# A change to a kernel

A Trainium2 kernel in Tile. Each change is traced through the code before it is run; then its result is given, and at the end why.

## The reference

~~~python
import numpy as np
import jax
import jax.numpy as jnp
def _softmax(x, axis=-1):
    return jax.nn.softmax(x, axis=axis)
def _gelu(x):
    return jax.nn.gelu(x, approximate=True)
def _silu(x):
    return jax.nn.silu(x)
def _sigmoid(x):
    return jax.nn.sigmoid(x)
def _layernorm(x, axis=-1, eps=1e-05):
    m = jnp.mean(x, axis=axis, keepdims=True)
    v = jnp.var(x, axis=axis, keepdims=True)
    return (x - m) / jnp.sqrt(v + eps)
def _scatter_add(tgt, idx, src, axis=0):
    return tgt.at[idx].add(src)
def _segment_sum(src, seg, n):
    return jax.ops.segment_sum(src, seg, n)
kernel_name = 'mk_adaln_ffn_d1_seqx_r2_a35757'
def setup_inputs(seed: int=0):
    np.random.seed(seed)
    _w = jnp.asarray
    def _rec_inputs():
        import jax
        import jax.numpy as jnp
        _rk = jax.random.key(seed)
        x = 0.5 + 0.2887 * jax.random.normal(jax.random.fold_in(_rk, 1), (8, 1024, 512), jnp.float32)
        _lenS = 1024 - jax.random.randint(jax.random.fold_in(_rk, 7), (8,), 0, max(1, 1024 // 4) + 1, jnp.int32)
        _lenS2 = 1024 - jax.random.randint(jax.random.fold_in(_rk, 8), (8,), 0, max(1, 1024 // 4) + 1, jnp.int32)
        condB_zX = jax.random.uniform(jax.random.fold_in(_rk, 11), (8,), jnp.float32, 0.0, 0.983423)
        condB_zY = jax.random.uniform(jax.random.fold_in(_rk, 12), (8,), jnp.float32, 0.0, 0.979075)
        condB_zR = jax.random.uniform(jax.random.fold_in(_rk, 13), (8,), jnp.float32, 0.0, 0.9968)
        return (x, condB_zX, condB_zY, condB_zR)
    x, condB_zX, condB_zY, condB_zR = _rec_inputs()
    def _L0_cond_setup():
        import jax, jax.numpy as jnp
        import numpy as np
        key = jax.random.key(seed)
        k1, k2, k3, k4 = jax.random.split(key, 4)
        B, H, W = (64, 512, 512)
        return {'y': jax.random.uniform(k1, (B, H, W), dtype=jnp.float32), 'zX': jax.random.uniform(k2, (B, 1), dtype=jnp.float32), 'zY': jax.random.uniform(k3, (B, 1), dtype=jnp.float32), 'zR': jax.random.uniform(k4, (B, 1), dtype=jnp.float32), 'dx': 1, 'dy': 1}
    _L0_cond_all = _L0_cond_setup()
    _L0_cond_in = {k: v for k, v in _L0_cond_all.items() if k in ()}
    del _L0_cond_all
    def _L0_ffn_setup():
        import jax, jax.numpy as jnp
        import numpy as np
        LORA_DIM = 16
        LORA_TOKEN_INDEX = 1
        B, S, D, H = (4, 1024, 512, 2048)
        key = jax.random.key(seed)
        ks = jax.random.split(key, 6)
        x = jax.random.normal(ks[0], (B, S, D), dtype=jnp.float32)
        W1 = jax.random.normal(ks[1], (H, D), dtype=jnp.float32) * 0.02
        b1 = jnp.zeros((H,), dtype=jnp.float32)
        W2 = jax.random.normal(ks[2], (D, H), dtype=jnp.float32) * 0.02
        b2 = jnp.zeros((D,), dtype=jnp.float32)
        scale = jnp.asarray(0.001, dtype=jnp.float32)
        return {'x': x, 'W1': W1, 'b1': b1, 'W2': W2, 'b2': b2, 'scale': scale}
    _L0_ffn_all = _L0_ffn_setup()
    _L0_ffn_in = {k: v for k, v in _L0_ffn_all.items() if k in ('W1', 'b1', 'W2', 'b2', 'scale')}
    del _L0_ffn_all
    return {'x': x, 'condB_zX': condB_zX, 'condB_zY': condB_zY, 'condB_zR': condB_zR, 'L0_ffn_W1': _L0_ffn_in['W1'], 'L0_ffn_b1': _L0_ffn_in['b1'], 'L0_ffn_W2': _L0_ffn_in['W2'], 'L0_ffn_b2': _L0_ffn_in['b2'], 'L0_ffn_scale': _L0_ffn_in['scale']}
def reference(x, condB_zX, condB_zY, condB_zR, L0_ffn_W1, L0_ffn_b1, L0_ffn_W2, L0_ffn_b2, L0_ffn_scale):
    import jax
    import jax.numpy as jnp
    def _L0_cond_ref(y, zX, zY, zR, dx, dy):
        import jax, jax.numpy as jnp
        import numpy as np
        yp_x = jnp.pad(y, ((0, 0), (0, 0), (1, 1)), mode='reflect')
        lap_x = (yp_x[:, :, :-2] - 2.0 * y + yp_x[:, :, 2:]) / (dx * dx)
        yp_y = jnp.pad(y, ((0, 0), (1, 1), (0, 0)), mode='reflect')
        lap_y = (yp_y[:, :-2, :] - 2.0 * y + yp_y[:, 2:, :]) / (dy * dy)
        du_dt = zX[:, :, None] * lap_x + zY[:, :, None] * lap_y + zR[:, :, None] * y * (1.0 - y)
        return du_dt
    def _L0_ffn_ref(x, W1, b1, W2, b2, scale):
        import jax, jax.numpy as jnp
        import numpy as np
        LORA_DIM = 16
        LORA_TOKEN_INDEX = 1
        B, S, D, H = (4, 1024, 512, 2048)
        Bx, Sx, Dx = x.shape
        Hx = W1.shape[0]
        lt = jax.lax.dynamic_slice_in_dim(x, LORA_TOKEN_INDEX, LORA_DIM, axis=1)
        even = lt[:, ::2, :]
        odd = lt[:, 1::2, :]
        m1 = (even[:, :4, :, None] * odd[:, :4, None, :]).reshape(Bx, Hx, Dx)
        m2 = (even[:, 4:, :, None] * odd[:, 4:, None, :]).reshape(Bx, Dx, Hx)
        h = jnp.einsum('bsd,hd->bsh', x, W1) + scale * jnp.einsum('bsd,bhd->bsh', x, m1) + b1
        h = jax.nn.gelu(h, approximate=False)
        out = jnp.einsum('bsh,oh->bso', h, W2) + scale * jnp.einsum('bsh,boh->bso', h, m2) + b2
        return out
    x = x + _L0_ffn_ref(_L0_cond_ref(x, condB_zX[:, None], condB_zY[:, None], condB_zR[:, None], 1, 1), L0_ffn_W1, L0_ffn_b1, L0_ffn_W2, L0_ffn_b2, L0_ffn_scale)
    return x
_drawn_inputs = setup_inputs
def setup_inputs(seed=0):
    import zlib
    import numpy as np
    out = dict(_drawn_inputs(seed))
    spreads = {'L0_ffn_b1': (0.0, 0.1), 'L0_ffn_b2': (0.0, 0.1)}
    factors = {'condB_zR': 3.461}
    for name, (base, spread) in spreads.items():
        noise = np.random.default_rng([zlib.crc32(name.encode()), seed]).standard_normal(out[name].shape)
        drawn = base * np.exp(spread * noise) if base else spread * noise
        out[name] = jnp.asarray(drawn.astype(out[name].dtype))
    for name, factor in factors.items():
        out[name] = (out[name] * factor).astype(out[name].dtype)
    return out
~~~

## The kernel

This version passes the check below.

~~~python
from contextlib import ExitStack
import concourse.bass as bass
import concourse.tile as tile
from concourse import mybir
from concourse._compat import with_exitstack
F32 = mybir.dt.float32
F32R = mybir.dt.float32r
AF = mybir.ActivationFunctionType
ALU = mybir.AluOpType
@with_exitstack
def kernel_body(
    ctx: ExitStack,
    tc: tile.TileContext,
    x: bass.AP,
    zx: bass.AP,
    zy: bass.AP,
    zr: bass.AP,
    w1: bass.AP,
    b1: bass.AP,
    w2: bass.AP,
    b2: bass.AP,
    scale: bass.AP,
    out: bass.AP,
):
    nc = tc.nc
    P = 128
    NB, S, D = x.shape
    H = w1.shape[0]
    NQ = H // D
    NT = 8 * NQ
    LA = 2
    const = ctx.enter_context(tc.tile_pool(name="const", bufs=1))
    xin = ctx.enter_context(tc.tile_pool(name="xin", bufs=1))
    tmp = ctx.enter_context(tc.tile_pool(name="tmp", bufs=6))
    stg = ctx.enter_context(tc.tile_pool(name="stg", bufs=5))
    ytp = ctx.enter_context(tc.tile_pool(name="ytp", bufs=2))
    ring = ctx.enter_context(tc.tile_pool(name="ring", bufs=4))
    gp = ctx.enter_context(tc.tile_pool(name="gp", bufs=3))
    ep = ctx.enter_context(tc.tile_pool(name="ep", bufs=2))
    accp = ctx.enter_context(tc.tile_pool(name="accp", bufs=2))
    ps_h = ctx.enter_context(tc.tile_pool(name="ps_h", bufs=4, space=bass.MemoryType.PSUM))
    ps_o = ctx.enter_context(tc.tile_pool(name="ps_o", bufs=1, space=bass.MemoryType.PSUM))
    w1b = const.tile([P, 4, NQ, 4, P], F32, name="w1b")
    w2b = const.tile([P, NQ, 4, D], F32, name="w2b")
    b2bc = const.tile([P, D], F32, name="b2bc")
    b1t = const.tile([P, 32], F32, name="b1t")
    zxs = const.tile([P, NB], F32, name="zxs")
    zys = const.tile([P, NB], F32, name="zys")
    zrs = const.tile([P, NB], F32, name="zrs")
    nzr = const.tile([P, NB], F32, name="nzr")
    k0s = const.tile([P, NB], F32, name="k0s")
    scl = const.tile([P, 1], F32, name="scl")
    xt = x.tensor
    ot = out.tensor
    def bcast(ap, n):
        return bass.AP(ap.tensor, 0, [[0, P], [1, n]])
    xtiles = {}
    def load_x(b, blk):
        X = xin.tile([P, 18, 130], F32, name="X")
        xtiles[b, blk] = X
        for g in range(4):
            c0 = 1 if g == 0 else 0
            c1 = 129 if g == 3 else 130
            col = 128 * g - 1 + c0
            lo, hi = 32 * g, 32 * g + 32
            row = S * b + 512 * blk - 1
            def src(r, npart, nrow, s0=0):
                off = (row + 16 * s0 + r) * D + col
                return bass.AP(xt, off, [[16 * D, npart], [D, nrow], [1, c1 - c0]])
            if b == 0 and blk == 0:
                nc.sync.dma_start(X[lo:hi, 1:18, c0:c1], src(1, 32, 17))
                nc.sync.dma_start(X[lo + 1 : hi, 0:1, c0:c1], src(0, 31, 1, 1))
            elif b == NB - 1 and blk == 1:
                nc.sync.dma_start(X[lo:hi, 0:17, c0:c1], src(0, 32, 17))
                nc.sync.dma_start(X[lo : hi - 1, 17:18, c0:c1], src(17, 31, 1))
            else:
                nc.sync.dma_start(X[lo:hi, :, c0:c1], src(0, 32, 18))
            if blk == 0:
                nc.gpsimd.tensor_copy(X[lo : lo + 1, 0, c0:c1], X[lo : lo + 1, 2, c0:c1])
            else:
                nc.sync.dma_start(
                    X[hi - 1 : hi, 17:18, c0:c1],
                    bass.AP(xt, (S * b + S - 2) * D + col, [[D, 1], [D, 1], [1, c1 - c0]]),
                )
        nc.gpsimd.tensor_copy(X[0:32, :, 0:1], X[0:32, :, 2:3])
        nc.gpsimd.tensor_copy(X[96:128, :, 129:130], X[96:128, :, 127:128])
    acc = {}
    def load_acc(b, blk):
        A = accp.tile([P, 4, D], F32, name="A")
        acc[b, blk] = A
        for jl in range(4):
            nc.sync.dma_start(
                A[32 * jl : 32 * jl + 32, :, :],
                bass.AP(xt, (S * b + 512 * blk + jl) * D, [[16 * D, 32], [4 * D, 4], [1, D]]),
            )
        for n in range(4):
            nc.gpsimd.tensor_tensor(A[:, n, :], A[:, n, :], b2bc, ALU.add)
    def store_acc(b, blk):
        A = acc.pop((b, blk))
        for jl in range(4):
            nc.sync.dma_start(
                bass.AP(ot, (S * b + 512 * blk + jl) * D, [[16 * D, 32], [4 * D, 4], [1, D]]),
                A[32 * jl : 32 * jl + 32, :, :],
            )
    def prep_w(q):
        A = accp.tile([P, 16, P], F32, name="A")
        B = accp.tile([P, 16, P], F32, name="A")
        for g in range(4):
            gs_ = slice(32 * g, 32 * g + 32)
            nc.sync.dma_start(
                A[gs_], bass.AP(w1.tensor, q * D * D + P * g, [[D, 32], [32 * D, 16], [1, P]])
            )
        for g in range(4):
            gs_ = slice(32 * g, 32 * g + 32)
            nc.sync.dma_start(
                B[gs_], bass.AP(w2.tensor, q * D + P * g, [[H, 32], [32 * H, 16], [1, P]])
            )
        for k in range(4):
            nc.vector.transpose(
                w1b[:, :, q, :, 32 * k : 32 * k + 32].rearrange("p d h c -> p h d c"),
                A[:, 4 * k : 4 * k + 4, :].rearrange("p h (d c) -> p h d c", d=4),
            )
        for k in range(4):
            nc.vector.transpose(
                w2b[:, q, :, P * k : P * k + P].rearrange("p f (k s) -> p k f s", k=4),
                B[:, 4 * k : 4 * k + 4, :].rearrange("p k (f c) -> p k f c", f=4),
            )
    stash = {}
    osc = {}
    stage = {}
    def chunk(b, blk, n):
        X = xtiles[b, blk]
        r = 4 * n + 1
        xc = X[:, r : r + 4, 1:129]
        ta = tmp.tile([P, 4, P], F32, name="t")
        tb = tmp.tile([P, 4, P], F32, name="t")
        tcc = tmp.tile([P, 4, P], F32, name="t")
        y = tmp.tile([P, 4, P], F32, name="t")
        nc.scalar.activation(
            tcc, xc, AF.Identity, bias=k0s[:, b : b + 1], scale=nzr[:, b : b + 1]
        )
        nc.vector.tensor_tensor(ta, X[:, r : r + 4, 0:128], X[:, r : r + 4, 2:130], ALU.add)
        nc.vector.tensor_tensor(
            tb, X[:, r - 1 : r + 3, 1:129], X[:, r + 1 : r + 5, 1:129], ALU.add
        )
        nc.vector.tensor_tensor(tcc, tcc, xc, ALU.mult)
        nc.vector.scalar_tensor_tensor(ta, ta, zxs[:, b : b + 1], tcc, ALU.mult, ALU.add)
        nc.vector.scalar_tensor_tensor(y, tb, zys[:, b : b + 1], ta, ALU.mult, ALU.add)
        st = stg.tile([P, 4, P], F32, name="st")
        stage[b, blk, n] = st
        nc.vector.transpose(
            st.rearrange("p f (j s) -> p j f s", j=4), y.rearrange("p j (f c) -> p j f c", f=4)
        )
        if blk == 0:
            if n == 0:
                stash[b] = ep.tile([P, 8, P], F32, name="stash")
                osc[b] = ep.tile([P, 4, 8], F32, name="osc")
            nc.scalar.activation(
                stash[b][:, 2 * n : 2 * n + 2, :], y[:, 1:4:2, :], AF.Copy, scale=scl[:, 0:1]
            )
            o = osc[b]
            if n == 0:
                nc.scalar.copy(o[:, :, 0:1], st[:, :, 64:65])
                nc.scalar.copy(o[:, :, 7:8], st[:, :, 1:2])
            else:
                nc.scalar.copy(o[:, :, 2 * n - 1 : 2 * n + 1], st[:, :, 0:65:64])
    yt = {}
    def split_y(b, blk, n):
        if n == 0:
            yt[b, blk] = (
                ytp.tile([P, 4, 512], F32R, name="yhi"),
                ytp.tile([P, 4, 512], F32R, name="ylo"),
            )
        yh, yl = yt[b, blk]
        st = stage.pop((b, blk, n))
        cs = slice(128 * n, 128 * n + 128)
        nc.scalar.copy(yh[:, :, cs], st)
        nc.vector.tensor_tensor(yl[:, :, cs], st, yh[:, :, cs].bitcast(F32), ALU.subtract)
    evs = {}
    def bcast_e(b, q):
        e1 = ep.tile([P, 4, P], F32, name="e1")
        e2 = ep.tile([P, 4, P], F32, name="e2")
        evs[b, q] = (e1, e2)
        sv = stash[b]
        for g in range(4):
            cs = slice(32 * g, 32 * g + 32)
            nc.gpsimd.partition_broadcast(
                e1[:, :, cs], sv[32 * g : 32 * g + 1, q, :].rearrange("p (f c) -> p f c", f=4)
            )
            nc.gpsimd.partition_broadcast(e2[:, :, cs], sv[32 * g : 32 * g + 1, 4:8, q::4])
    w1e = {}
    w2e = {}
    def split_w(name, eff):
        hi = ring.tile([P, 4, P], F32R, name=name + "h")
        lo = ring.tile([P, 4, P], F32R, name=name + "l")
        nc.scalar.copy(hi, eff)
        nc.vector.tensor_tensor(lo, eff, hi.bitcast(F32), ALU.subtract)
        return hi, lo
    def fold1(b, q, f):
        e1 = evs[b, q][0]
        o = osc[b]
        eff = tmp.tile([P, 4, P], F32, name="t")
        for fd in range(4):
            nc.vector.scalar_tensor_tensor(
                eff[:, fd, :], e1[:, f, :], o[:, fd, q : q + 1], w1b[:, fd, q, f, :],
                ALU.mult, ALU.add,
            )
        w1e[b, q, f] = split_w("w1", eff)
    def fold2(b, q, f):
        e2 = evs[b, q][1]
        o = osc[b]
        eff = tmp.tile([P, 4, P], F32, name="t")
        for t in range(4):
            nc.vector.scalar_tensor_tensor(
                eff[:, t, :], e2[:, t, :], o[:, f, 4 + t : 5 + t], w2b[:, q, f, P * t : P * t + P],
                ALU.mult, ALU.add,
            )
        w2e[b, q, f] = split_w("w2", eff)
    gs = {}
    def where(i):
        b, s = divmod(i, NT)
        return b, s // 8, (s // 4) % 2, s % 4
    def mm1(i):
        b, q, blk, f = where(i)
        wh, wl = w1e[b, q, f]
        yh, yl = yt[b, blk]
        h = ps_h.tile([P, 512], F32, name="h")
        for fd in range(4):
            for k, (w, y) in enumerate(((wh, yh), (wh, yl), (wl, yh))):
                nc.tensor.matmul(
                    h, w[:, fd, :], y[:, fd, :], start=fd == 0 and k == 0, stop=fd == 3 and k == 2
                )
        g = tmp.tile([P, 512], F32, name="t")
        gh = gp.tile([P, 512], F32R, name="gh")
        gl = gp.tile([P, 512], F32R, name="gl")
        nc.scalar.activation(g, h, AF.Gelu, bias=b1t[:, 4 * q + f : 4 * q + f + 1])
        nc.scalar.copy(gh, g)
        nc.vector.tensor_tensor(gl, g, gh.bitcast(F32), ALU.subtract)
        gs[i] = (gh, gl)
    pso = {}
    def mm2(i):
        b, q, blk, f = where(i)
        wh, wl = (w.rearrange("p t o -> p (t o)") for w in w2e[b, q, f])
        gh, gl = gs.pop(i)
        for n in range(4):
            if f == 0:
                pso[n] = ps_o.tile([P, D], F32, name=f"o{n}")
            cs = slice(128 * n, 128 * n + 128)
            for k, (g, w) in enumerate(((gh, wh), (gh, wl), (gl, wh))):
                nc.tensor.matmul(
                    pso[n], g[:, cs], w, start=f == 0 and k == 0, stop=f == 3 and k == 2
                )
        if f == 3:
            A = acc[b, blk]
            for n in range(4):
                nc.vector.tensor_tensor(A[:, n, :], pso[n], A[:, n, :], ALU.add)
            if q == NQ - 1:
                store_acc(b, blk)
    ev = {}
    def at(step, fn, *a):
        ev.setdefault(step, []).append((fn, a))
    first = -40
    for b in range(NB):
        B = NT * b
        if b == 0:
            for n in range(4):
                at(-26 + n, chunk, 0, 0, n)
            for n in range(4):
                at(-10, split_y, 0, 0, n)
            at(-12, bcast_e, 0, 0)
            for f in range(4):
                at(-8 + f, fold1, 0, 0, f)
                at(-8 + f, fold2, 0, 0, f)
        else:
            at(B - 28, load_x, b, 0)
            for n, s in enumerate((22, 21, 14, 13)):
                at(B - s, chunk, b, 0, n)
            for n in range(4):
                at(B - 5, split_y, b, 0, n)
        at(B - 12, load_x, b, 1)
        for n, s in enumerate((6, 5, 4, 3)):
            at(B - s, chunk, b, 1, n)
            at(B - (2, 2, 1, 0)[n], split_y, b, 1, n)
        for q in range(NQ):
            Q = B + 8 * q
            if Q == 0:
                continue
            at(Q - 6, bcast_e, b, q)
            for f in range(4):
                at(Q - 4 + f, fold1, b, q, f)
                at(Q - 2 + f, fold2, b, q, f)
        for blk in range(2):
            at(B + 4 * blk, load_acc, b, blk)
    for q in range(1, NQ):
        at(q - 4, prep_w, q)
    for dst, src in ((zxs, zx), (zys, zy), (zrs, zr)):
        nc.scalar.dma_start(dst, bcast(src, NB))
    nc.scalar.dma_start(scl, bcast(scale, 1))
    load_x(0, 0)
    nc.vector.tensor_scalar(nzr, zrs, -1.0, None, ALU.mult)
    nc.vector.scalar_tensor_tensor(k0s, zxs, -2.0, zrs, ALU.mult, ALU.add)
    nc.vector.scalar_tensor_tensor(k0s, zys, -2.0, k0s, ALU.mult, ALU.add)
    prep_w(0)
    b1r = const.tile([P, 32], F32, name="b1r")
    nc.gpsimd.memset(b1r, 0.0)
    for g in range(4):
        for q in range(NQ):
            lo = 32 * g + 4 * q
            nc.gpsimd.dma_start(
                b1r[lo : lo + 4, :],
                bass.AP(b1.tensor, D * q + P * g, [[32, 4], [1, 32]]),
            )
    nc.vector.transpose(b1t, b1r)
    nc.scalar.dma_start(b2bc, bcast(b2, D))
    N = NB * NT
    for i in range(first, N):
        if 0 <= i + LA < N:
            mm1(i + LA)
        if i >= 0:
            mm2(i)
        for fn, a in ev.get(i, ()):
            fn(*a)
_INS = [
    "x", "condB_zX", "condB_zY", "condB_zR",
    "L0_ffn_W1", "L0_ffn_b1", "L0_ffn_W2", "L0_ffn_b2", "L0_ffn_scale",
]
_OUTS = [((8, 1024, 512), "float32")]
def kernel(**inputs):
    import numpy as _np
    import concourse.bacc as _bacc
    import concourse.tile as _tile
    from concourse import mybir as _mybir
    from concourse.bass_utils import run_bass_kernel_spmd as _run
    nc = _bacc.Bacc("TRN2", target_bir_lowering=False, num_devices=1)
    arrays, args = {}, []
    for name in _INS:
        a = _np.ascontiguousarray(inputs[name])
        if a.ndim == 0:
            a = a.reshape(1)
        arrays[f"in_{name}_dram"] = a
        args.append(nc.dram_tensor(f"in_{name}_dram", a.shape, _mybir.dt.from_np(a.dtype), kind="ExternalInput").ap())
    for i, (shape, dtype) in enumerate(_OUTS):
        dt = _mybir.dt.from_np(_np.dtype(dtype))
        args.append(nc.dram_tensor(f"out_{i}_dram", shape, dt, kind="ExternalOutput").ap())
    with _tile.TileContext(nc) as tc:
        kernel_body(tc, *args)
    r = _run(nc, [arrays], core_ids=[0])
    got = tuple(r.results[0][f"out_{i}_dram"] for i in range(len(_OUTS)))
    return got[0]
~~~

## The check

Each version is built for the chip and then run in the instruction-level simulator with its race detector on. The run must end, and the outputs must be finite and agree with the reference within bounds. A version can fail by a data race, a semaphore race, a deadlock, NaN or inf, wrong values, a read of memory that it has not written, or a refusal by the build. The simulator fills memory that was never written with NaN and refuses most reads of bytes that still belong to an earlier tile. Tile gives a tile its slot at its first write; tiles of one tag take their slots in the order in which the code first writes them, while other ready work may be reordered; a deadlock over slots is found when the kernel is built.

## Change 1, to the kernel above

~~~diff
--- before.py
+++ after.py
@@ -3,6 +3,7 @@
 import concourse.tile as tile
 from concourse import mybir
 from concourse._compat import with_exitstack
+from concourse.masks import make_identity
 F32 = mybir.dt.float32
 F32R = mybir.dt.float32r
 AF = mybir.ActivationFunctionType
@@ -28,22 +29,39 @@
     H = w1.shape[0]
     NQ = H // D
     NT = 8 * NQ
-    LA = 2
+    LA = 3
+    ACTF = {1:1,2:1}
+    F1 = LA + 2
+    F2 = 3
+    FA = 2,3
+    FB = 2,3
+    X1 = (-1,0,1,2)
+    WE = 0
+    W1 = -1
+    W2 = 0
+    R23 = (0, 1)
+    CW = 4
+    EB = 7
+    CH0 = (18, 16, 14, 12)
+    CH1 = (9, 7, 5, 3)
+    SP0 = (5, 5, 5, 5)
+    SP1 = (2, 2, 1, 0)
     const = ctx.enter_context(tc.tile_pool(name="const", bufs=1))
     xin = ctx.enter_context(tc.tile_pool(name="xin", bufs=1))
-    tmp = ctx.enter_context(tc.tile_pool(name="tmp", bufs=6))
+    tmp = ctx.enter_context(tc.tile_pool(name="tmp", bufs=4))
     stg = ctx.enter_context(tc.tile_pool(name="stg", bufs=5))
     ytp = ctx.enter_context(tc.tile_pool(name="ytp", bufs=2))
     ring = ctx.enter_context(tc.tile_pool(name="ring", bufs=4))
-    gp = ctx.enter_context(tc.tile_pool(name="gp", bufs=3))
+    gp = ctx.enter_context(tc.tile_pool(name="gp", bufs=4))
     ep = ctx.enter_context(tc.tile_pool(name="ep", bufs=2))
     accp = ctx.enter_context(tc.tile_pool(name="accp", bufs=2))
     ps_h = ctx.enter_context(tc.tile_pool(name="ps_h", bufs=4, space=bass.MemoryType.PSUM))
     ps_o = ctx.enter_context(tc.tile_pool(name="ps_o", bufs=1, space=bass.MemoryType.PSUM))
-    w1b = const.tile([P, 4, NQ, 4, P], F32, name="w1b")
+    w1b = const.tile([P, NQ, 4, D], F32, name="w1b")
     w2b = const.tile([P, NQ, 4, D], F32, name="w2b")
+    ident = const.tile([P, P], F32, name="ident")
     b2bc = const.tile([P, D], F32, name="b2bc")
-    b1t = const.tile([P, 32], F32, name="b1t")
+    b1t = const.tile([P, NQ, 4], F32, name="b1t")
     zxs = const.tile([P, NB], F32, name="zxs")
     zys = const.tile([P, NB], F32, name="zys")
     zrs = const.tile([P, NB], F32, name="zrs")
@@ -55,35 +73,43 @@
     def bcast(ap, n):
         return bass.AP(ap.tensor, 0, [[0, P], [1, n]])
     xtiles = {}
-    def load_x(b, blk):
-        X = xin.tile([P, 18, 130], F32, name="X")
+    def load_x(b, blk, X=None, cuts=(0, 18), eng=nc.gpsimd):
+        if X is None:
+            X = xin.tile([P, 18, 130], F32, name="X")
         xtiles[b, blk] = X
-        for g in range(4):
-            c0 = 1 if g == 0 else 0
-            c1 = 129 if g == 3 else 130
-            col = 128 * g - 1 + c0
-            lo, hi = 32 * g, 32 * g + 32
-            row = S * b + 512 * blk - 1
-            def src(r, npart, nrow, s0=0):
-                off = (row + 16 * s0 + r) * D + col
-                return bass.AP(xt, off, [[16 * D, npart], [D, nrow], [1, c1 - c0]])
-            if b == 0 and blk == 0:
-                nc.sync.dma_start(X[lo:hi, 1:18, c0:c1], src(1, 32, 17))
-                nc.sync.dma_start(X[lo + 1 : hi, 0:1, c0:c1], src(0, 31, 1, 1))
-            elif b == NB - 1 and blk == 1:
-                nc.sync.dma_start(X[lo:hi, 0:17, c0:c1], src(0, 32, 17))
-                nc.sync.dma_start(X[lo : hi - 1, 17:18, c0:c1], src(17, 31, 1))
-            else:
-                nc.sync.dma_start(X[lo:hi, :, c0:c1], src(0, 32, 18))
-            if blk == 0:
-                nc.gpsimd.tensor_copy(X[lo : lo + 1, 0, c0:c1], X[lo : lo + 1, 2, c0:c1])
-            else:
-                nc.sync.dma_start(
-                    X[hi - 1 : hi, 17:18, c0:c1],
-                    bass.AP(xt, (S * b + S - 2) * D + col, [[D, 1], [D, 1], [1, c1 - c0]]),
-                )
-        nc.gpsimd.tensor_copy(X[0:32, :, 0:1], X[0:32, :, 2:3])
-        nc.gpsimd.tensor_copy(X[96:128, :, 129:130], X[96:128, :, 127:128])
+        row = S * b + 512 * blk - 1
+        cols = [(1, 130), (0, 130), (0, 130), (0, 129)]
+        def dma(g, s0, s1, r0, r1, at=None):
+            c0, c1 = cols[g]
+            if at is None:
+                at = row + 16 * s0 + r0
+            nc.sync.dma_start(
+                X[32 * g + s0 : 32 * g + s1, r0:r1, c0:c1],
+                bass.AP(
+                    xt, at * D + 128 * g - 1 + c0,
+                    [[16 * D, s1 - s0], [D, r1 - r0], [1, c1 - c0]],
+                ),
+            )
+        move = nc.scalar.copy if eng is nc.scalar else eng.tensor_copy
+        for r0, r1 in zip(cuts[:-1], cuts[1:]):
+            first = b == 0 and blk == 0 and r0 == 0
+            final = b == NB - 1 and blk == 1 and r1 == 18
+            for g in range(4):
+                dma(g, 0, 32, r0 + first, r1 - final)
+            rs = slice(max(r0, 1), min(r1, 17))
+            move(X[0:32, rs, 0:1], X[0:32, rs, 2:3])
+            move(X[96:128, rs, 129:130], X[96:128, rs, 127:128])
+            for g in range(4):
+                if first:
+                    dma(g, 1, 32, 0, 1)
+                if final:
+                    dma(g, 0, 31, 17, 18)
+                if blk == 0 and r0 == 0:
+                    lo = 32 * g
+                    c0, c1 = cols[g]
+                    move(X[lo : lo + 1, 0, c0:c1], X[lo : lo + 1, 2, c0:c1])
+                if blk == 1 and r1 == 18:
+                    dma(g, 31, 32, 17, 18, S * b + S - 2)
     acc = {}
     def load_acc(b, blk):
         A = accp.tile([P, 4, D], F32, name="A")
@@ -95,65 +121,88 @@
             )
         for n in range(4):
             nc.gpsimd.tensor_tensor(A[:, n, :], A[:, n, :], b2bc, ALU.add)
-    def store_acc(b, blk):
-        A = acc.pop((b, blk))
+    def store_acc(b, blk, n0=0, n1=4):
+        A = acc[b, blk]
         for jl in range(4):
             nc.sync.dma_start(
-                bass.AP(ot, (S * b + 512 * blk + jl) * D, [[16 * D, 32], [4 * D, 4], [1, D]]),
-                A[32 * jl : 32 * jl + 32, :, :],
-            )
-    def prep_w(q):
-        A = accp.tile([P, 16, P], F32, name="A")
-        B = accp.tile([P, 16, P], F32, name="A")
-        for g in range(4):
-            gs_ = slice(32 * g, 32 * g + 32)
-            nc.sync.dma_start(
-                A[gs_], bass.AP(w1.tensor, q * D * D + P * g, [[D, 32], [32 * D, 16], [1, P]])
-            )
-        for g in range(4):
-            gs_ = slice(32 * g, 32 * g + 32)
-            nc.sync.dma_start(
-                B[gs_], bass.AP(w2.tensor, q * D + P * g, [[H, 32], [32 * H, 16], [1, P]])
-            )
-        for k in range(4):
-            nc.vector.transpose(
-                w1b[:, :, q, :, 32 * k : 32 * k + 32].rearrange("p d h c -> p h d c"),
-                A[:, 4 * k : 4 * k + 4, :].rearrange("p h (d c) -> p h d c", d=4),
-            )
-        for k in range(4):
-            nc.vector.transpose(
-                w2b[:, q, :, P * k : P * k + P].rearrange("p f (k s) -> p k f s", k=4),
-                B[:, 4 * k : 4 * k + 4, :].rearrange("p k (f c) -> p k f c", f=4),
-            )
+                bass.AP(
+                    ot, (S * b + 512 * blk + 4 * n0 + jl) * D,
+                    [[16 * D, 32], [4 * D, n1 - n0], [1, D]],
+                ),
+                A[32 * jl : 32 * jl + 32, n0:n1, :],
+            )
+    w2n = {}
+    def load_w1(q):
+        nc.sync.dma_start(
+            w1b[:, q, :, :], bass.AP(w1.tensor, q * D * D, [[4 * D, P], [D, 4], [1, D]])
+        )
+    def load_w2(q):
+        w2n[q] = min(q + 1, NQ - 1)
+        nc.sync.dma_start(
+            w2b[:, w2n[q], :, :], bass.AP(w2.tensor, q * D, [[H, P], [P * H, 4], [1, D]])
+        )
+    def turn(pt, srcs):
+        for k, a in enumerate(srcs):
+            nc.tensor.transpose(pt[:, P * k : P * k + P], a, ident)
+    def bank(f, early):
+        if early:
+            return ps_o.tile([P, D], F32, name=f"o{f}")
+        return ps_h.tile([P, 512], F32, name="h")
+    turned = {}
+    def prep_w1(q, f, early=False):
+        turn_w1(q, f, early)
+        copy_w1(q, f)
+    def turn_w1(q, f, early=False):
+        pt = turned[q, f] = bank(f, early)
+        turn(pt, [w1b[:, q, f, k::4] for k in range(4)])
+    def copy_w1(q, f):
+        nc.scalar.copy(w1b[:, q, f, :], turned.pop((q, f)))
+    def prep_w2(q, fs, early=False):
+        pts = [bank(f, early) for f in fs]
+        for f, pt in zip(fs, pts):
+            turn(pt, [w2b[:, w2n[q], k, f::4] for k in range(4)])
+        for f, pt in zip(fs, pts):
+            nc.scalar.copy(w2b[:, q, f, :], pt)
     stash = {}
     osc = {}
     stage = {}
+    parts = {}
     def chunk(b, blk, n):
+        react(b, blk, n)
+        stencil(b, blk, n)
+        keep(b, blk, n)
+    def react(b, blk, n):
+        st = stg.tile([P, 4, P], F32, name="st")
+        stage[b, blk, n] = st
+        r = 4 * n + 1
+        nc.scalar.activation(
+            st, xtiles[b, blk][:, r : r + 4, 1:129], AF.Identity,
+            bias=k0s[:, b : b + 1], scale=nzr[:, b : b + 1],
+        )
+    def stencil(b, blk, n, mid=None):
         X = xtiles[b, blk]
         r = 4 * n + 1
-        xc = X[:, r : r + 4, 1:129]
         ta = tmp.tile([P, 4, P], F32, name="t")
-        tb = tmp.tile([P, 4, P], F32, name="t")
-        tcc = tmp.tile([P, 4, P], F32, name="t")
         y = tmp.tile([P, 4, P], F32, name="t")
-        nc.scalar.activation(
-            tcc, xc, AF.Identity, bias=k0s[:, b : b + 1], scale=nzr[:, b : b + 1]
-        )
         nc.vector.tensor_tensor(ta, X[:, r : r + 4, 0:128], X[:, r : r + 4, 2:130], ALU.add)
         nc.vector.tensor_tensor(
-            tb, X[:, r - 1 : r + 3, 1:129], X[:, r + 1 : r + 5, 1:129], ALU.add
+            y, X[:, r - 1 : r + 3, 1:129], X[:, r + 1 : r + 5, 1:129], ALU.add
         )
-        nc.vector.tensor_tensor(tcc, tcc, xc, ALU.mult)
-        nc.vector.scalar_tensor_tensor(ta, ta, zxs[:, b : b + 1], tcc, ALU.mult, ALU.add)
-        nc.vector.scalar_tensor_tensor(y, tb, zys[:, b : b + 1], ta, ALU.mult, ALU.add)
-        st = stg.tile([P, 4, P], F32, name="st")
-        stage[b, blk, n] = st
+        if mid:
+            mid()
+        st = stage[b, blk, n]
+        nc.vector.tensor_tensor(st, st, X[:, r : r + 4, 1:129], ALU.mult)
+        nc.vector.scalar_tensor_tensor(ta, ta, zxs[:, b : b + 1], st, ALU.mult, ALU.add)
+        nc.vector.scalar_tensor_tensor(y, y, zys[:, b : b + 1], ta, ALU.mult, ALU.add)
+        parts[b, blk, n] = y, st
         nc.vector.transpose(
-            st.rearrange("p f (j s) -> p j f s", j=4), y.rearrange("p j (f c) -> p j f c", f=4)
+            st.rearrange("p f (j s) -> p j f s", j=4), y.rearrange("p j (c f) -> p j f c", f=4)
         )
+    def keep(b, blk, n):
+        y, st = parts.pop((b, blk, n))
         if blk == 0:
-            if n == 0:
-                stash[b] = ep.tile([P, 8, P], F32, name="stash")
+            if b not in stash:
+                stash[b] = const.tile([P, 8, P], F32, name="stash")
                 osc[b] = ep.tile([P, 4, 8], F32, name="osc")
             nc.scalar.activation(
                 stash[b][:, 2 * n : 2 * n + 2, :], y[:, 1:4:2, :], AF.Copy, scale=scl[:, 0:1]
@@ -166,7 +215,7 @@
                 nc.scalar.copy(o[:, :, 2 * n - 1 : 2 * n + 1], st[:, :, 0:65:64])
     yt = {}
     def split_y(b, blk, n):
-        if n == 0:
+        if (b, blk) not in yt:
             yt[b, blk] = (
                 ytp.tile([P, 4, 512], F32R, name="yhi"),
                 ytp.tile([P, 4, 512], F32R, name="ylo"),
@@ -176,73 +225,96 @@
         cs = slice(128 * n, 128 * n + 128)
         nc.scalar.copy(yh[:, :, cs], st)
         nc.vector.tensor_tensor(yl[:, :, cs], st, yh[:, :, cs].bitcast(F32), ALU.subtract)
-    evs = {}
-    def bcast_e(b, q):
-        e1 = ep.tile([P, 4, P], F32, name="e1")
-        e2 = ep.tile([P, 4, P], F32, name="e2")
-        evs[b, q] = (e1, e2)
-        sv = stash[b]
+    e1s = {}
+    e2s = {}
+    def bcast_e1(b, q):
+        assert b + 1 not in stash
+        e1 = e1s[b, q] = ep.tile([P, 4, P], F32, name="e1")
         for g in range(4):
             cs = slice(32 * g, 32 * g + 32)
             nc.gpsimd.partition_broadcast(
-                e1[:, :, cs], sv[32 * g : 32 * g + 1, q, :].rearrange("p (f c) -> p f c", f=4)
-            )
-            nc.gpsimd.partition_broadcast(e2[:, :, cs], sv[32 * g : 32 * g + 1, 4:8, q::4])
+                e1[:, :, cs],
+                stash[b][32 * g : 32 * g + 1, q, :].rearrange("p (c f) -> p f c", f=4),
+            )
+    def bcast_e2(b, q):
+        assert b + 1 not in stash
+        e2 = e2s[b, q] = ep.tile([P, 4, P], F32, name="e2")
+        for g in range(4):
+            cs = slice(32 * g, 32 * g + 32)
+            nc.gpsimd.partition_broadcast(
+                e2[:, :, cs], stash[b][32 * g : 32 * g + 1, 4:8, q::4]
+            )
     w1e = {}
     w2e = {}
-    def split_w(name, eff):
+    def fold(name, e, o, base, on_act):
         hi = ring.tile([P, 4, P], F32R, name=name + "h")
         lo = ring.tile([P, 4, P], F32R, name=name + "l")
+        eff = tmp.tile([P, 4, P], F32, name="t")
+        base = base.rearrange("p (k h) -> p k h", k=4)
+        for k in range(4):
+            if on_act:
+                nc.scalar.activation(eff[:, k, :], e[k], AF.Copy, scale=o[k])
+            else:
+                nc.vector.scalar_tensor_tensor(
+                    eff[:, k, :], e[k], o[k], base[:, k, :], ALU.mult, ALU.add
+                )
+        if on_act:
+            nc.vector.tensor_tensor(eff, eff, base, ALU.add)
         nc.scalar.copy(hi, eff)
         nc.vector.tensor_tensor(lo, eff, hi.bitcast(F32), ALU.subtract)
         return hi, lo
-    def fold1(b, q, f):
-        e1 = evs[b, q][0]
-        o = osc[b]
-        eff = tmp.tile([P, 4, P], F32, name="t")
-        for fd in range(4):
-            nc.vector.scalar_tensor_tensor(
-                eff[:, fd, :], e1[:, f, :], o[:, fd, q : q + 1], w1b[:, fd, q, f, :],
-                ALU.mult, ALU.add,
-            )
-        w1e[b, q, f] = split_w("w1", eff)
-    def fold2(b, q, f):
-        e2 = evs[b, q][1]
-        o = osc[b]
-        eff = tmp.tile([P, 4, P], F32, name="t")
-        for t in range(4):
-            nc.vector.scalar_tensor_tensor(
-                eff[:, t, :], e2[:, t, :], o[:, f, 4 + t : 5 + t], w2b[:, q, f, P * t : P * t + P],
-                ALU.mult, ALU.add,
-            )
-        w2e[b, q, f] = split_w("w2", eff)
+    def fold1(b, q, f, on_act=False):
+        e = e1s[b, q][:, f, :]
+        o = [osc[b][:, k, q : q + 1] for k in range(4)]
+        w1e[b, q, f] = fold("w1", [e] * 4, o, w1b[:, q, f, :], on_act)
+    def fold2(b, q, f, on_act=False):
+        e = [e2s[b, q][:, k, :] for k in range(4)]
+        o = [osc[b][:, f, 4 + k : 5 + k] for k in range(4)]
+        w2e[b, q, f] = fold("w2", e, o, w2b[:, q, f, :], on_act)
+    plain = [(q, blk) for q in range(NQ) for blk in range(2)]
+    opening = [(0, 0), (1, 0), (1, 1), (0, 1)] + plain[4:]
+    steps = []
+    for b in range(NB):
+        groups = opening if b == 0 else plain
+        for k, (q, blk) in enumerate(groups):
+            steps += [(b, q, blk, f, k) for f in range(4)]
+    N = len(steps)
     gs = {}
-    def where(i):
-        b, s = divmod(i, NT)
-        return b, s // 8, (s // 4) % 2, s % 4
-    def mm1(i):
-        b, q, blk, f = where(i)
+    hs = {}
+    def mm1(i, c0=0, c1=512):
+        b, q, blk, f = steps[i][:4]
         wh, wl = w1e[b, q, f]
         yh, yl = yt[b, blk]
-        h = ps_h.tile([P, 512], F32, name="h")
+        if c0 == 0:
+            hs[i] = ps_h.tile([P, 512], F32, name="h")
+            gs[i] = (
+                gp.tile([P, 512], F32R, name="gh"),
+                gp.tile([P, 512], F32R, name="gl"),
+            )
+        h = hs[i]
+        gh, gl = gs[i]
+        cs = slice(c0, c1)
         for fd in range(4):
             for k, (w, y) in enumerate(((wh, yh), (wh, yl), (wl, yh))):
                 nc.tensor.matmul(
-                    h, w[:, fd, :], y[:, fd, :], start=fd == 0 and k == 0, stop=fd == 3 and k == 2
+                    h[:, cs], w[:, fd, :], y[:, fd, cs],
+                    start=fd == 0 and k == 0, stop=fd == 3 and k == 2,
                 )
-        g = tmp.tile([P, 512], F32, name="t")
-        gh = gp.tile([P, 512], F32R, name="gh")
-        gl = gp.tile([P, 512], F32R, name="gl")
-        nc.scalar.activation(g, h, AF.Gelu, bias=b1t[:, 4 * q + f : 4 * q + f + 1])
-        nc.scalar.copy(gh, g)
-        nc.vector.tensor_tensor(gl, g, gh.bitcast(F32), ALU.subtract)
-        gs[i] = (gh, gl)
+    def act1(i, c0=0, c1=512):
+        b, q, blk, f = steps[i][:4]
+        h = hs[i]
+        gh, gl = gs[i]
+        cs = slice(c0, c1)
+        g = tmp.tile([P, 512], F32, name="t")[:, cs]
+        nc.scalar.activation(g, h[:, cs], AF.Gelu, bias=b1t[:, q, f : f + 1])
+        nc.scalar.copy(gh[:, cs], g)
+        nc.vector.tensor_tensor(gl[:, cs], g, gh[:, cs].bitcast(F32), ALU.subtract)
     pso = {}
-    def mm2(i):
-        b, q, blk, f = where(i)
+    def mm2(i, ns=range(4)):
+        b, q, blk, f, pos = steps[i]
         wh, wl = (w.rearrange("p t o -> p (t o)") for w in w2e[b, q, f])
-        gh, gl = gs.pop(i)
-        for n in range(4):
+        gh, gl = gs[i]
+        for n in ns:
             if f == 0:
                 pso[n] = ps_o.tile([P, D], F32, name=f"o{n}")
             cs = slice(128 * n, 128 * n + 128)
@@ -252,74 +324,136 @@
                 )
         if f == 3:
             A = acc[b, blk]
-            for n in range(4):
+            for n in ns:
                 nc.vector.tensor_tensor(A[:, n, :], pso[n], A[:, n, :], ALU.add)
-            if q == NQ - 1:
+            if pos >= 2 * NQ - 2 and len(ns) == 4:
                 store_acc(b, blk)
     ev = {}
     def at(step, fn, *a):
         ev.setdefault(step, []).append((fn, a))
-    first = -40
     for b in range(NB):
         B = NT * b
-        if b == 0:
-            for n in range(4):
-                at(-26 + n, chunk, 0, 0, n)
-            for n in range(4):
-                at(-10, split_y, 0, 0, n)
-            at(-12, bcast_e, 0, 0)
-            for f in range(4):
-                at(-8 + f, fold1, 0, 0, f)
-                at(-8 + f, fold2, 0, 0, f)
-        else:
+        if b > 0:
             at(B - 28, load_x, b, 0)
-            for n, s in enumerate((22, 21, 14, 13)):
+            for n, s in enumerate(CH0):
                 at(B - s, chunk, b, 0, n)
-            for n in range(4):
-                at(B - 5, split_y, b, 0, n)
-        at(B - 12, load_x, b, 1)
-        for n, s in enumerate((6, 5, 4, 3)):
-            at(B - s, chunk, b, 1, n)
-            at(B - (2, 2, 1, 0)[n], split_y, b, 1, n)
-        for q in range(NQ):
-            Q = B + 8 * q
+            for n, s in enumerate(SP0):
+                at(B - s, split_y, b, 0, n)
+            at(B - 12, load_x, b, 1)
+            for n, s in enumerate(CH1):
+                at(B - s, chunk, b, 1, n)
+            for n, s in enumerate(SP1):
+                at(B - s, split_y, b, 1, n)
+            for blk in range(2):
+                at(B + 4 * blk, load_acc, b, blk)
+        groups = opening if b == 0 else plain
+        starts = [
+            (B + 4 * k, q) for k, (q, blk) in enumerate(groups)
+            if k == 0 or groups[k - 1][0] != q
+        ]
+        for n, (Q, q) in enumerate(starts):
             if Q == 0:
                 continue
-            at(Q - 6, bcast_e, b, q)
+            if n > 1:
+                at(starts[n - 2][0] + 1, bcast_e1, b, q)
+                at(starts[n - 2][0] + 1, bcast_e2, b, q)
+            elif b > 0:
+                at(B - EB, bcast_e1, b, q)
+                at(B - EB, bcast_e2, b, q)
             for f in range(4):
-                at(Q - 4 + f, fold1, b, q, f)
-                at(Q - 2 + f, fold2, b, q, f)
-        for blk in range(2):
-            at(B + 4 * blk, load_acc, b, blk)
-    for q in range(1, NQ):
-        at(q - 4, prep_w, q)
-    for dst, src in ((zxs, zx), (zys, zy), (zrs, zr)):
-        nc.scalar.dma_start(dst, bcast(src, NB))
-    nc.scalar.dma_start(scl, bcast(scale, 1))
-    load_x(0, 0)
+                at(Q - F1 + f, fold1, b, q, f, ACTF[1])
+                at(Q - F2 + f, fold2, b, q, f, ACTF[2])
+    warm = const.tile([P, 1], F32, name="warm")
+    nc.vector.memset(warm, 0.0)
+    nc.scalar.activation(warm, warm, AF.Gelu)
+    nc.scalar.dma_start(zys, bcast(zy, NB))
+    nc.gpsimd.dma_start(zrs, bcast(zr, NB))
+    nc.gpsimd.dma_start(zxs, bcast(zx, NB))
+    load_x(0, 0, cuts=(0, 10, 18), eng=nc.vector)
+    nc.gpsimd.dma_start(scl, bcast(scale, 1))
+    make_identity(nc, ident)
+    load_w1(0)
+    nc.gpsimd.dma_start(b1t, bass.AP(b1.tensor, 0, [[4, P], [D, NQ], [1, 4]]))
+    nc.gpsimd.dma_start(b2bc, bcast(b2, D))
+    load_w2(0)
+    room = w1b[:, 2:4, :, :].rearrange("p q f d -> p (q f d)")[:, 0 : 18 * 130]
+    load_x(0, 1, X=room.rearrange("p (r c) -> p r c", c=130))
+    load_w1(1)
+    load_w2(1)
+    load_acc(0, 0)
     nc.vector.tensor_scalar(nzr, zrs, -1.0, None, ALU.mult)
     nc.vector.scalar_tensor_tensor(k0s, zxs, -2.0, zrs, ALU.mult, ALU.add)
     nc.vector.scalar_tensor_tensor(k0s, zys, -2.0, k0s, ALU.mult, ALU.add)
-    prep_w(0)
-    b1r = const.tile([P, 32], F32, name="b1r")
-    nc.gpsimd.memset(b1r, 0.0)
-    for g in range(4):
-        for q in range(NQ):
-            lo = 32 * g + 4 * q
-            nc.gpsimd.dma_start(
-                b1r[lo : lo + 4, :],
-                bass.AP(b1.tensor, D * q + P * g, [[32, 4], [1, 32]]),
-            )
-    nc.vector.transpose(b1t, b1r)
-    nc.scalar.dma_start(b2bc, bcast(b2, D))
-    N = NB * NT
-    for i in range(first, N):
-        if 0 <= i + LA < N:
-            mm1(i + LA)
-        if i >= 0:
+    for n in (1, 0):
+        react(0, 0, n)
+        stencil(0, 0, n)
+    keep(0, 0, 0)
+    bcast_e1(0, 0)
+    split_y(0, 0, 1)
+    split_y(0, 0, 0)
+    for f in range(4):
+        prep_w1(0, f, early=True)
+        fold1(0, 0, f, f in FA)
+        mm1(f, 0, 256)
+        if f == R23[0]:
+            react(0, 0, 2)
+        if f == R23[1]:
+            react(0, 0, 3)
+    keep(0, 0, 1)
+    for n in (2, 3):
+        stencil(0, 0, n)
+        keep(0, 0, n)
+    for f in range(4):
+        act1(f, 0, 256)
+    split_y(0, 0, 2)
+    split_y(0, 0, 3)
+    bcast_e2(0, 0)
+    prep_w2(0, range(4), early=True)
+    for f in range(4):
+        if f < WE:
+            turn_w1(1, f, early=True)
+    for f in range(4):
+        mm1(f, 256, 512)
+        fold2(0, 0, f, f in FB)
+        act1(f, 256, 512)
+        if f >= CW and f - CW < WE:
+            copy_w1(1, f - CW)
+    for f in range(max(0, min(4 - CW, WE)), WE):
+        copy_w1(1, f)
+    bcast_e1(0, 1)
+    bcast_e2(0, 1)
+    for f in range(4):
+        if f >= WE:
+            at(W1 + f, prep_w1, 1, f)
+        at(W2 + f, prep_w2, 1, (f,))
+    for n in range(4):
+        at(X1[n], chunk, 0, 1, n)
+        at(X1[n], split_y, 0, 1, n)
+    at(6, load_acc, 0, 1)
+    at(8, load_w1, 2)
+    at(8, load_w2, 2)
+    at(9, load_w1, 3)
+    at(13, load_w2, 3)
+    for f in range(4):
+        at(10 + f, prep_w1, 2, f)
+        at(10 + f, prep_w2, 2, (f,))
+        at(16 + f, prep_w1, 3, f)
+    at(18, prep_w2, 3, range(4))
+    done = 4
+    for i in range(-1, N):
+        while done <= min(i + LA, N - 1):
+            mm1(done)
+            act1(done)
+            done += 1
+        if 0 <= i < N - 2:
             mm2(i)
         for fn, a in ev.get(i, ()):
             fn(*a)
+    for n in range(4):
+        for i in (N - 2, N - 1):
+            mm2(i, (n,))
+        if n % 2:
+            store_acc(NB - 1, 1, n - 1, n + 1)
 _INS = [
     "x", "condB_zX", "condB_zY", "condB_zR",
     "L0_ffn_W1", "L0_ffn_b1", "L0_ffn_W2", "L0_ffn_b2", "L0_ffn_scale",
~~~

### Trace

1. Diff by hunk.
   - Import: `make_identity`.
   - Constants: `LA=3`, `F1=5`, `F2=3`, `W1=-1`, `W2=0`, `WE=0`, CH/SP step tables. `tmp` goes 6→4 and `gp` 3→4.
   - Const tiles: `w1b` becomes `[P,NQ,4,D]`, `ident` is new, `b1t` is `[P,NQ,4]`.
   - `load_x`: row cuts, a mover engine, an optional outside tile. `store_acc` takes ranges.
   - `prep_w` splits into `load_w1`/`load_w2` and PE transposes through `h` or `o{f}` banks. Raw `w2` is staged in slot `min(q+1,3)`.
   - `chunk` becomes `react`/`stencil`/`keep`; features become `(c f)`; `stash` moves to `const`.
   - Folds: optional ACT path. `mm1`/`act1` split by columns, and `steps` reorders batch 0.
   - Schedule: new event list, a hand-written prologue and a split tail.

2. Feature layout. `y.rearrange("p j (c f) -> p j f c", f=4)` puts column 4c+f of block g at partition 32g+c, so partition p, slot f holds feature 4p+f. `load_w1` puts row qD+4p+f at partition p, slot f. `turn` on `w1b[:, q, f, k::4]` gives partition c, slot k (feature 4c+k), with hidden unit 4p+f in the columns. Contraction indices agree. `b1t` with `[[4, P], [D, NQ], [1, 4]]` is b1[qD+4p+f], matching the output partitions of `mm1`.

3. W2 layout. Slot k of the raw load holds outputs 128k+p. `turn` on `w2b[:, w2n[q], k, f::4]` gives hidden 4c+f by output 128k+p. That is the order `mm2` needs, provided the raw slot still holds the right q.

4. PSUM. Four `h` plus four `o{n}` banks make eight. `mm1(f,0,256)` then `mm1(f,256,512)` both use `start` in one bank. The Trainium skill's PSUM page says `first_mm` clears the bits over the bank but not the data. The first half is finished before the second starts, so its sums survive. Packed transposes do not accumulate.

5. SBUF bytes per partition.
   - const: 32768·2 + 512 + 2048 + 64 + 160 + 8 + 4096 = 72424.
   - xin 9360, tmp 8192, stg 10240, ytp 32768, ring 32768, gp 16384, ep 8448, accp 16384.
   - The sum is 206968 against about 212,800 (about 208 KiB). It fits by about 5,800.

6. `room`: `w1b[:, 2:4]` is 4096 floats and X needs 2340. It is read by `chunk(0,1,n)` at steps -1..2, and `load_w1(2)` overwrites it at step 8. In order.

7. Slots of `stg` (5). With NT=32 and b=1, chunks at steps 14, 16, 18, 20 and 23 hold five `st`. Does `chunk(1,1,1)` at step 25 need a sixth before `split_y(1,0,·)` at step 27? Yes. The split needs `st` tiles already written and a `yhi` slot freed by `mm1(27)` at step 24; it does not need the sixth `st`. Its work is therefore ready while the `react` waits, and the scheduler may bring it forward. The two `tmp` tiles that this chunk may hold leave two for `g` and `eff`. No cycle shows.

8. Other rings.
   - `gp`: steps i..i+3 are live, four slots.
   - `w1` ring: `fold1(0,0)` again at 7+f takes the slot last read by `mm1(8+f)`, issued at step 5+f.
   - `w2` ring: 9+f against `mm2(8+f)` at step 8+f.
   - `tmp` in the prologue: `y` of n=1 is held to `keep(0,0,1)` and three others turn over. Slots come from a free pool, so `eff` can use those.
   - `accp`: `load_acc(1,0)` at 32 follows the store at 27.
   - `stash`: the last `bcast` for b=0 is step 13 and b=1 begins at 14, so the assertion holds.

9. Weight readiness for q=1. `opening` gives starts (0,q0), (4,q1), (12,q0), (16,q2), (24,q3). In the batch loop `at(Q - F1 + f, fold1, b, q, f, ACTF[1])` with Q=4 and F1=5 files `fold1(0,1,f)` at step -1+f. Who transposes `w1b[:,1,f]` first? `at(W1 + f, prep_w1, 1, f)` is filed at -1+f also, but only after the prologue, hence later in the source. `ev.setdefault(step, []).append` keeps filing order and `for fn, a in ev.get(i, ())` runs it. At step -1 the list therefore has `fold1(0,1,0)` ahead of `prep_w1(1,0)`; steps 0, 1 and 2 repeat this for f=1..3.

10. Does anything transpose q=1 earlier? The prologue has `if f < WE: turn_w1(1, f, early=True)` with WE=0, so it never runs. `range(max(0, min(4 - CW, WE)), WE)` is empty. `fold1(0,1,f)` thus reads the raw rows loaded by `load_w1(1)`: initialised, finite, but hidden on partitions instead of features. Tile keeps program order here, so the read sees raw data and the transpose copy waits for it. `w1e[0,1,f]` is wrong for steps 4..11, both blocks of batch 0.

11. Size. A quarter of batch 0's hidden units use scrambled W1 of scale 0.02. The hidden values are finite but unrelated to the reference, and the FFN output in batch 0 moves by a large fraction of itself. Later batches fold from the transposed slot.

12. Weight readiness for the rest.
   - q=1 `prep_w2` at f against `fold2` at 1+f: in time.
   - q=2 `prep_w1` at 10+f against `fold1` at 11+f: in time.
   - q=3: 16+f against 19+f, and 18 against 21+f.
   - Raw W2 for q=2 and q=3 both sit in slot 3 (`min(3,3)`, `min(4,3)`). `at(13, load_w2, 3)` is filed before the loop's `at(10 + f, prep_w2, 2, (f,))`, whose f=3 lands on step 13. The load therefore comes first in program order and `prep_w2(2,(3,))` transposes q=3's columns. `w2b[:,2,3,:]` is then wrong for all batches: 128 of 2048 hidden units meet the wrong output weights.

13. Tail. `mm2(N-2)` and `mm2(N-1)` run bank by bank, `store_acc` after n=1 and n=3 covers 0..2 and 2..4. In order.

14. Weighing. Both faults are fixed by program order and certain on every schedule. Tile's tracking orders the accesses, so no race arises, and all data read was written, so no NaN follows. The slot question of step 7 is the only path to an earlier failure, and no cycle was found. The forecast is that the run ends with finite, wrong outputs: batch 0 through the untransposed W1 of q=1, all batches through the overwritten raw W2.

Verdict before the run: it gives wrong values (chance of passing: 4 in 100).

### Result

The version gave wrong values.

~~~text
output 0 (8, 1024, 512): relative error 1.285e-01 (under 2e-2 is asked for); farthest at (2, 6, 374): 0.018898427486419678 for 0.5635190010070801
~~~

## Trying a fix

Steps 9 and 12 found both faults: `fold1(0,1,f)` reads slot 1 before `prep_w1(1,f)`, and `load_w2(3)` replaces raw W2 before `prep_w2(2,(3,))`. The relative error 1.285e-01 has its farthest element in batch 2, which only the lasting step 12 fault reaches.

~~~diff
--- before.py
+++ after.py
@@ -332,4 +332,6 @@
     def at(step, fn, *a):
         ev.setdefault(step, []).append((fn, a))
+    for f in range(WE, 4):
+        at(W1 + f, prep_w1, 1, f)
     for b in range(NB):
         B = NT * b
@@ -424,6 +426,4 @@
     bcast_e2(0, 1)
     for f in range(4):
-        if f >= WE:
-            at(W1 + f, prep_w1, 1, f)
         at(W2 + f, prep_w2, 1, (f,))
     for n in range(4):
@@ -434,5 +434,5 @@
     at(8, load_w2, 2)
     at(9, load_w1, 3)
-    at(13, load_w2, 3)
+    at(14, load_w2, 3)
     for f in range(4):
         at(10 + f, prep_w1, 2, f)
~~~

Filing `prep_w1` first puts each transpose ahead of its fold in the same step. `load_w2(3)` at 14 follows the last `prep_w2` of q=2 at 13 and still precedes `prep_w2(3)` at 18. Slot counts and space stay unchanged. Folds now wait for an `h` bank, but prologue activations free those banks without needing the folds. A third wrong value hidden by these two remains the small risk. Chance of passing: 92 in 100.

The patched version passed the check.

The run confirms the two moves together: the outputs agree and no slot deadlock appears (not run on a chip). Neither move was tested alone. The patch cures both faults: each transpose precedes its fold, and raw slot 3 is read before the reload. It gives up one step of lead for `load_w2(3)`. `F1 = LA + 1` would also cure the fold, and filing `prep_w2(2, …)` before a load at 13 the reload.

## Why change 1 failed

`at` appends and `ev.get(i, ())` is walked in filing order, so within one step the earlier filing comes first; Tile keeps dependent accesses in that traced order. The code shows both. Before the change `prep_w(1)` ran at step -3 and its first fold at step 4, and raw W2 was staged in its own `accp` tile. A chip would compute the same wrong products, since the program itself is wrong (not run).

The trace in hindsight. The forecast was right. Steps 9 and 10 found the fold before the transpose; step 12 found the early reload of raw W2. Recounted: fold at −1+f, raw slot 3 shared, 512 and 128 units, and 206968 bytes of tile data all hold. The about 5,800 bytes to spare in step 5 leave out Tile's padding of each slot to 32 bytes, which takes 72 of them; the kernel still fits. Step 7 left open whether the scheduler would bring the split forward; the failing version's run reached its output comparison, so the `stg` slots did not deadlock. The patched version has neither fault and passed.

To carry over. When work is filed into per-step lists, compare the step numbers of every producer and consumer, and where they share one, check which was filed first, including a reload of a shared staging slot against its last reader.
